# A change to a kernel

A Trainium2 kernel in Tile. Each change is traced through the code before it is run; then its result is given, and at the end why.

## The kernel

This version passes the check below.

~~~python
from contextlib import ExitStack
import concourse.bass as bass
import concourse.tile as tile
from concourse import mybir
from concourse._compat import with_exitstack
from concourse.bass import ts
F32 = mybir.dt.float32
I32 = mybir.dt.int32
AF = mybir.ActivationFunctionType
ALU = mybir.AluOpType
AX = mybir.AxisListType
EPS = 1e-5
@with_exitstack
def gated_xattn_moe_kernel(
    ctx: ExitStack,
    tc: tile.TileContext,
    x: bass.AP,
    ctxT: bass.AP,
    gates: bass.AP,
    wqT: bass.AP,
    wkT: bass.AP,
    bqk: bass.AP,
    rw1: bass.AP,
    rw2: bass.AP,
    w1: bass.AP,
    b1p: bass.AP,
    w2: bass.AP,
    b2: bass.AP,
    out: bass.AP,
):
    nc = tc.nc
    P = 128
    B, L, D = x.shape
    N = ctxT.shape[2]
    DQ = wqT.shape[1]
    R, E = rw2.shape
    I = w1.shape[2]
    T = B * L
    NT = T // P
    LT = L // P
    NN = N // P
    DC = D // P
    IC = I // P
    K = 2
    G = K * NT
    XS = (K * T - E) // P
    NS = E + XS
    SURE = (K * T) // P - E
    assert R == P and DQ == P and ctxT.shape[0] == P and L == N == D
    const = ctx.enter_context(tc.tile_pool(name="const", bufs=1))
    keep = ctx.enter_context(tc.tile_pool(name="keep", bufs=1))
    wpool = ctx.enter_context(tc.tile_pool(name="wpool", bufs=E))
    small = ctx.enter_context(tc.tile_pool(name="small", bufs=4))
    psum = ctx.enter_context(tc.tile_pool(name="psum", bufs=8, space=bass.MemoryType.PSUM))
    dram = ctx.enter_context(tc.tile_pool(name="dram", bufs=1, space=bass.MemoryType.DRAM))
    first = ExitStack()
    early = first.enter_context(tc.tile_pool(name="early", bufs=1))
    work = first.enter_context(tc.tile_pool(name="work", bufs=2))
    def bank(name):
        return psum.tile([P, 512], F32, tag="bank", name=name)
    rows = dram.tile([T, D], F32, name="rows")
    total = out.rearrange("b l d -> (b l) d")
    ctx_sb = early.tile([P, B, N], F32, name="ctx_sb")
    wq_sb = early.tile([P, DQ], F32, name="wq_sb")
    wk_sb = early.tile([P, DQ], F32, name="wk_sb")
    bqk_sb = const.tile([P, 2], F32, name="bqk_sb")
    tg = const.tile([P, 2], F32, name="tg")
    g_sb = const.tile([P, 2], F32, name="g_sb")
    rw1_sb = const.tile([P, DC, R], F32, name="rw1_sb")
    rw2_sb = const.tile([P, E], F32, name="rw2_sb")
    b1_sb = const.tile([P, E, IC], F32, name="b1_sb")
    acc = keep.tile([P, NT, D], F32, name="acc")
    gsum = keep.tile([P, E, D], F32, name="gsum")
    xv = x.rearrange("b (t p) d -> p (b t) d", p=P)
    nc.scalar.dma_start(out=wq_sb, in_=wqT)
    nc.scalar.dma_start(out=wk_sb, in_=wkT)
    for b in range(B):
        nc.sync.dma_start(out=ctx_sb[:, b, :], in_=ctxT[:, b, :])
        nc.scalar.dma_start(out=acc[:, b * LT : (b + 1) * LT, :], in_=xv[:, b * LT : (b + 1) * LT, :])
        if b == 0:
            nc.sync.dma_start(out=bqk_sb, in_=bqk)
    nc.scalar.dma_start(out=g_sb, in_=gates[0].partition_broadcast(P))
    nc.scalar.dma_start(out=rw1_sb, in_=rw1.rearrange("(c p) r -> p c r", p=P))
    nc.scalar.dma_start(out=rw2_sb, in_=rw2)
    nc.scalar.dma_start(out=b1_sb, in_=b1p)
    def weights(s, e):
        w1_sb = wpool.tile([P, DC, I], F32, tag="w1", name=f"w1_{s}")
        w2_sb = wpool.tile([P, IC, D], F32, tag="w2", name=f"w2_{s}")
        if isinstance(e, int):
            src1, src2 = w1[e], w2[e]
        else:
            src1, src2 = w1[bass.ds(e, 1)][0], w2[bass.ds(e, 1)][0]
        nc.sync.dma_start(out=w1_sb, in_=src1.rearrange("(c p) i -> p c i", p=P))
        nc.sync.dma_start(out=w2_sb, in_=src2.rearrange("(c p) d -> p c d", p=P))
        return w1_sb, w2_sb
    ones = const.tile([P, P], F32, name="ones")
    nc.vector.memset(ones, 1.0)
    halves = const.tile([P, 1], F32, name="halves")
    nc.vector.memset(halves, -0.5)
    def iota(shape, pattern, base, channel, name):
        t = const.tile(shape, F32, name=name)
        nc.gpsimd.iota(
            t, pattern=pattern, base=base, channel_multiplier=channel,
            allow_small_or_imprecise_dtypes=True,
        )
        return t
    row = iota([P, P], [[1, P]], 0, 0, "row")
    pid = iota([P, 1], [[0, 1]], 0, 1, "pid")
    ident = const.tile([P, P], F32, name="ident")
    nc.vector.tensor_scalar(ident, row, pid, None, ALU.is_equal)
    before = const.tile([P, P], F32, name="before")
    nc.vector.tensor_scalar(before, row, pid, None, ALU.is_gt)
    iota8 = iota([P, NT, E], [[0, NT], [1, E]], -E, 0, "iota8")
    slot_of = iota([P, G, NS], [[0, G], [1, NS]], 0, 0, "slot_of")
    token1 = iota([P, K, NT], [[0, K], [P, NT]], 1, 1, "token1")
    more = iota([P, E, E - 1], [[0, E], [P, E - 1]], P, 0, "more")
    extra = iota([P, XS, E], [[1, XS], [0, E]], 0, 0, "extra")
    jump = iota([P, E], [[-P, E]], (E - 1) * P, 0, "jump")
    apart = iota([P, 1], [[0, 1]], T + 1, 1, "apart")
    restart = const.tile([P, E, G], F32, name="restart")
    nc.vector.memset(restart, 1.0)
    nc.vector.memset(restart[:, :, 0:1], 0.0)
    nc.gpsimd.memset(gsum, 0.0)
    nc.scalar.activation(tg, g_sb, AF.Tanh)
    qT = early.tile([P, B * N], F32, name="qT")
    kT = early.tile([P, B * N], F32, name="kT")
    ctx_f = ctx_sb.rearrange("p b n -> p (b n)")
    def project(j):
        for dst, w, col in ((qT, wq_sb, 0), (kT, wk_sb, 1)):
            ps = bank(f"qk_{j}_{col}")
            nc.tensor.matmul(ps, lhsT=w, rhs=ctx_f[:, ts(j, 512)], start=True, stop=True)
            nc.scalar.activation(dst[:, ts(j, 512)], ps, AF.Identity, bias=bqk_sb[:, col : col + 1])
    def layernorm(b, name, xn):
        mv = small.tile([P, LT, 2], F32, tag="mv", name=f"mv_{name}")
        rstd = small.tile([P, LT], F32, tag="rstd", name=f"rstd_{name}")
        for t in range(LT):
            st = small.tile([P, 6], F32, tag="st", name=f"st_{name}_{t}")
            nc.vector.bn_stats(st, acc[:, b * LT + t, :])
            nc.vector.bn_aggr(mv[:, t, :], st)
        nc.vector.tensor_scalar(rstd, mv[:, :, 1], EPS, None, ALU.add)
        nc.gpsimd.tensor_tensor(rstd, rstd, halves.to_broadcast([P, LT]), ALU.pow)
        for t in range(LT):
            nc.vector.tensor_scalar(
                xn[:, t, :], acc[:, b * LT + t, :], mv[:, t, 0:1], rstd[:, t : t + 1], ALU.subtract, ALU.mult
            )
    def transposed(name, xn, dst):
        ps = bank(f"tr_{name}")
        for t in range(LT):
            for c in range(DC):
                nc.tensor.transpose(ps[:, c * L + t * P : c * L + (t + 1) * P], xn[:, t, ts(c, P)], ident)
        nc.scalar.copy(dst, ps.rearrange("p (c l) -> p c l", c=DC))
    rT = early.tile([P, T], F32, name="rT")
    atts, xnTs, pres = {}, {}, {}
    def scores(b):
        if (b * N) % 512 == 0:
            project(b * N // 512)
        en = bank(f"en_{b}")
        for m in range(NN):
            nc.tensor.matmul(
                en[:, ts(m, N)], lhsT=qT[:, b * N + m * P : b * N + (m + 1) * P],
                rhs=kT[:, ts(b, N)], start=True, stop=True,
            )
        nmax = small.tile([P, NN], F32, tag="nmax", name=f"nmax_{b}")
        nc.vector.tensor_reduce(
            nmax, en.rearrange("p (m n) -> p m n", m=NN), AX.X, ALU.max, negate=True
        )
        att = work.tile([P, NN, N], F32, tag="att", name=f"att_{b}")
        den = small.tile([P, NN], F32, tag="den", name=f"den_{b}")
        for m in range(NN):
            nc.scalar.activation(
                att[:, m, :], en[:, ts(m, N)], AF.Exp,
                bias=nmax[:, m : m + 1], accum_out=den[:, m : m + 1],
            )
        rden = small.tile([P, NN], F32, tag="rden", name=f"rden_{b}")
        nc.vector.reciprocal(rden, den)
        for m in range(NN):
            nc.vector.tensor_scalar(
                att[:, m, :], att[:, m, :], rden[:, m : m + 1], tg[:, 0:1], ALU.mult, ALU.mult
            )
        atts[b] = att
    def first_norm(b):
        xn = work.tile([P, LT, D], F32, tag="xn", name=f"xn_a{b}")
        layernorm(b, f"a{b}", xn)
        xnT = work.tile([P, NN, L], F32, tag="xnT", name=f"xnT_{b}")
        transposed(f"a{b}", xn, xnT)
        xnTs[b] = xnT
    def attend(b):
        att = atts.pop(b)
        pt = bank(f"pt_{b}")
        for m in range(NN):
            for n in range(NN):
                nc.tensor.transpose(
                    pt[:, n * N + m * P : n * N + (m + 1) * P], att[:, m, ts(n, P)], ident
                )
        attT = work.tile([P, NN, N], F32, tag="attT", name=f"attT_{b}")
        nc.scalar.copy(attT, pt.rearrange("p (n m) -> p n m", n=NN))
        po = bank(f"po_{b}")
        xnT = xnTs.pop(b)
        for t in range(LT):
            for n in range(NN):
                nc.tensor.matmul(
                    po[:, ts(t, N)], lhsT=xnT[:, n, ts(t, P)], rhs=attT[:, n, :],
                    start=(n == 0), stop=(n == NN - 1),
                )
        xb = acc[:, b * LT : (b + 1) * LT, :]
        nc.vector.tensor_tensor(xb, po.rearrange("p (t m) -> p t m", t=LT), xb, ALU.add)
        nc.sync.dma_start(
            out=total[b * L : (b + 1) * L, :].rearrange("(t p) d -> p t d", p=P), in_=xb
        )
    def second_norm(b):
        xn = work.tile([P, LT, D], F32, tag="xf", name=f"xn_f{b}")
        layernorm(b, f"f{b}", xn)
        nc.sync.dma_start(
            out=rows[b * L : (b + 1) * L, :].rearrange("(t p) d -> p t d", p=P), in_=xn
        )
        xT = work.tile([P, DC, L], F32, tag="xT", name=f"xT_{b}")
        transposed(f"f{b}", xn, xT)
        if b % 2 == 0:
            pres[b // 2] = bank(f"r_{b}")
        ps = pres[b // 2][:, ts(b % 2, L)]
        for c in range(DC):
            nc.tensor.matmul(
                ps, lhsT=rw1_sb[:, c, :], rhs=xT[:, c, :], start=(c == 0), stop=(c == DC - 1)
            )
    def logits(b):
        nc.scalar.activation(rT[:, ts(b, L)], pres[b // 2][:, ts(b % 2, L)], AF.Gelu)
        for t in range(b * LT, (b + 1) * LT):
            nc.tensor.matmul(lg[:, ts(t, E)], lhsT=rT[:, ts(t, P)], rhs=rw2_sb, start=True, stop=True)
    static = []
    scores(0)
    first_norm(0)
    scores(1)
    first_norm(1)
    attend(0)
    static.append(weights(0, 0))
    scores(2)
    first_norm(2)
    second_norm(0)
    attend(1)
    static.append(weights(1, 1))
    scores(3)
    first_norm(3)
    second_norm(1)
    attend(2)
    static.append(weights(2, 2))
    second_norm(2)
    attend(3)
    second_norm(3)
    lg = bank("lg")
    for b in range(B):
        logits(b)
    gb1 = const.tile([P, E, IC], F32, name="gb1")
    nc.scalar.activation(gb1, b1_sb, AF.Gelu)
    for e in range(3, E):
        static.append(weights(e, e))
    nc.sync.dma_start(out=gsum[0:1, :, :], in_=b2[None, :, :])
    def rt(name):
        return small.tile([P, NT, E], F32, tag=name, bufs=1, name=name)
    def col(name):
        return small.tile([P, NT, 1], F32, tag=name, bufs=1, name=name)
    def wide(a):
        return a.to_broadcast([P, NT, E])
    lgv = lg[:, 0 : NT * E].rearrange("p (t e) -> p t e", e=E)
    hot = keep.tile([P, E, K, NT], F32, name="hot")
    wgt = keep.tile([P, K, NT], F32, name="wgt")
    choice = keep.tile([P, K, NT], F32, name="choice")
    def top(k, left):
        mk, cand, ohk = col(f"m{k}"), rt(f"cand{k}"), rt(f"oh{k}")
        ik = choice[:, k, :].rearrange("p (t o) -> p t o", o=1)
        nc.vector.tensor_reduce(mk, left, AX.X, ALU.max)
        nc.vector.tensor_tensor(cand, left, wide(mk), ALU.is_equal)
        nc.vector.tensor_tensor(cand, cand, iota8, ALU.mult)
        nc.vector.tensor_reduce(ik, cand, AX.X, ALU.min)
        nc.vector.tensor_tensor(ohk, iota8, wide(ik), ALU.is_equal)
        return mk, ohk
    lmax, oh0 = top(0, lgv)
    prob = rt("prob")
    nc.vector.tensor_tensor(prob, lgv, wide(lmax), ALU.subtract)
    nc.scalar.activation(prob, prob, AF.Exp)
    left = rt("left")
    nc.vector.scalar_tensor_tensor(left, oh0, -2.0, prob, ALU.mult, ALU.add)
    p1, oh1 = top(1, left)
    for k, ohk in enumerate((oh0, oh1)):
        nc.vector.tensor_copy(hot[:, :, k, :], ohk.rearrange("p t e -> p e t"))
    hot_f = hot.rearrange("p e k t -> p e (k t)")
    hot_l = hot.rearrange("p e k t -> p (e k t)")
    cnt = small.tile([P, E], F32, tag="cnt", bufs=1, name="cnt")
    cntk = small.tile([P, E, K], F32, tag="cntk", bufs=1, name="cntk")
    nc.vector.tensor_reduce(cnt, hot_f, AX.X, ALU.add)
    pc = bank("pc")
    nc.tensor.matmul(pc[:, 0:E], lhsT=before, rhs=cnt, start=True, stop=True)
    nc.tensor.matmul(pc[:, E : 2 * E], lhsT=ones, rhs=cnt, start=True, stop=True)
    rank = early.tile([P, E, G], F32, name="rank")
    nc.vector.tensor_tensor_scan(
        rank.rearrange("p e g -> p (e g)"), restart.rearrange("p e g -> p (e g)"), hot_l, 0.0,
        ALU.mult, ALU.add,
    )
    nc.vector.tensor_reduce(cntk, hot, AX.X, ALU.add)
    nc.tensor.matmul(
        pc[:, 2 * E : 4 * E], lhsT=ones, rhs=cntk.rearrange("p e k -> p (e k)"), start=True, stop=True
    )
    act = small.tile([P, 2 * E], F32, tag="act", bufs=1, name="act")
    over = small.tile([P, E, E - 1], F32, tag="over", bufs=1, name="over")
    beyond = small.tile([P, E], F32, tag="beyond", bufs=1, name="beyond")
    upto = small.tile([P, E], F32, tag="upto", bufs=1, name="upto")
    leap = small.tile([P, E], F32, tag="leap", bufs=1, name="leap")
    nc.vector.tensor_tensor(
        over, pc[:, E : 2 * E].rearrange("p (e o) -> p e o", o=1).to_broadcast([P, E, E - 1]), more, ALU.is_gt
    )
    nc.vector.tensor_reduce(beyond, over, AX.X, ALU.add)
    nc.vector.tensor_tensor_scan(upto, ones[:, 0:E], beyond, 0.0, ALU.mult, ALU.add)
    nc.vector.tensor_tensor(leap, upto, beyond, ALU.subtract)
    nc.vector.scalar_tensor_tensor(leap, leap, float(P), jump, ALU.mult, ALU.add)
    def by_group(a):
        return a.rearrange("p (e o) -> p e o", o=1).to_broadcast([P, E, G])
    nc.vector.tensor_tensor(rank, rank, by_group(pc[:, 0:E]), ALU.add)
    far = early.tile([P, E, G], F32, name="far")
    nc.vector.scalar_tensor_tensor(
        far, rank, float(P), by_group(leap), ALU.is_gt, ALU.mult
    )
    nc.vector.tensor_tensor(far, far, rank, ALU.add)
    nc.vector.tensor_tensor(far, far, hot_f, ALU.mult)
    posf = small.tile([P, G], F32, tag="posf", bufs=1, name="posf")
    home = small.tile([P, G], F32, tag="home", bufs=1, name="home")
    pos = small.tile([P, G], I32, tag="pos", bufs=1, name="pos")
    q_of = small.tile([P, G], I32, tag="q_of", bufs=1, name="q_of")
    s_of = small.tile([P, G, 1], I32, tag="s_of", bufs=1, name="s_of")
    qf = small.tile([P, G], F32, tag="qf", bufs=1, name="qf")
    nc.vector.tensor_reduce(posf, far.rearrange("p e g -> p g e"), AX.X, ALU.add)
    nc.vector.tensor_scalar(
        home, choice.rearrange("p k t -> p (k t)"), float(P), float(E * P - 1), ALU.mult, ALU.add
    )
    nc.vector.tensor_tensor(pos, posf, home, ALU.add)
    nc.vector.tensor_scalar(
        s_of.rearrange("p g o -> p (g o)"), pos, P.bit_length() - 1, None, ALU.arith_shift_right
    )
    nc.vector.tensor_scalar(q_of, pos, P - 1, None, ALU.bitwise_and)
    nc.vector.tensor_copy(qf, q_of)
    nc.vector.tensor_scalar(act, pc[:, 2 * E : 4 * E], 0.5, None, ALU.is_gt)
    lsum = col("lsum")
    nc.vector.tensor_reduce(lsum, prob, AX.X, ALU.add)
    w0 = wgt[:, 0, :].rearrange("p (t o) -> p t o", o=1)
    w1v = wgt[:, 1, :].rearrange("p (t o) -> p t o", o=1)
    nc.vector.reciprocal(w0, lsum)
    nc.vector.tensor_scalar(w0, w0, tg[:, 1:2], None, ALU.mult)
    nc.vector.tensor_tensor(w1v, w0, p1, ALU.mult)
    put = early.tile([P, G, NS, 2], F32, name="put")
    pick = early.tile([P, G, NS], F32, name="pick")
    nc.vector.tensor_tensor(pick, slot_of, s_of.to_broadcast([P, G, NS]), ALU.is_equal)
    def by_slot(a):
        return a.rearrange("p k (t o) -> p (k t) o", o=1).to_broadcast([P, G, NS])
    nc.vector.tensor_tensor(put[:, :, :, 0], pick, by_slot(token1), ALU.mult)
    nc.vector.tensor_tensor(put[:, :, :, 1], pick, by_slot(wgt), ALU.mult)
    inv = bank("inv")
    for g in range(G):
        hq = work.tile([P, P], F32, tag="hq", bufs=4, name=f"hq_{g}")
        nc.vector.tensor_scalar(hq, row, qf[:, g : g + 1], None, ALU.is_equal)
        nc.tensor.matmul(
            inv[:, 0 : 2 * NS], lhsT=hq, rhs=put[:, g, :, :].rearrange("p s v -> p (s v)"),
            start=(g == 0), stop=(g == G - 1),
        )
    invv = inv[:, 0 : 2 * NS].rearrange("p (s v) -> p s v", v=2)
    take = keep.tile([P, NS], I32, name="take")
    give = keep.tile([P, NS], I32, name="give")
    padf = small.tile([P, NS], F32, tag="padf", bufs=1, name="padf")
    share = keep.tile([P, NS], F32, name="share")
    nc.vector.tensor_scalar(take, invv[:, :, 0], -1.0, 0.0, ALU.add, ALU.max)
    nc.vector.tensor_scalar(padf, invv[:, :, 0], 0.0, apart, ALU.is_equal, ALU.mult)
    nc.vector.scalar_tensor_tensor(give, invv[:, :, 0], -1.0, padf, ALU.add, ALU.add)
    nc.vector.tensor_copy(share, invv[:, :, 1])
    past = small.tile([1, XS, E], F32, tag="past", bufs=1, name="past")
    whof = small.tile([1, XS], F32, tag="whof", bufs=1, name="whof")
    who = keep.tile([1, XS + 1], I32, name="who")
    nc.vector.tensor_tensor(
        past, extra[0:1], upto[0:1, :].rearrange("p (o e) -> p o e", o=1).to_broadcast([1, XS, E]), ALU.is_ge
    )
    nc.vector.tensor_reduce(whof, past, AX.X, ALU.add)
    nc.vector.tensor_scalar(who[:, 0:XS], whof, float(E - 1), None, ALU.min)
    nc.vector.tensor_copy(who[:, XS : XS + 1], upto[0:1, E - 1 : E])
    first.close()
    slotp = ctx.enter_context(tc.tile_pool(name="slotp", bufs=3))
    def gather(s):
        xg = slotp.tile([P, D], F32, tag="xg", name=f"xg_{s}")
        nc.gpsimd.indirect_dma_start(
            out=xg, out_offset=None, in_=rows[:, :],
            in_offset=bass.IndirectOffsetOnAxis(ap=take[:, s : s + 1], axis=0),
        )
        ps = bank(f"xt_{s}")
        for c in range(DC):
            nc.tensor.transpose(ps[:, ts(c, P)], xg[:, ts(c, P)], ident)
        xs = slotp.tile([P, DC, P], F32, tag="xs", name=f"xs_{s}")
        nc.vector.tensor_copy(xs, ps[:, 0:D].rearrange("p (c l) -> p c l", c=DC))
        return xs
    def first_layer(s, w1_sb, bias, gbias, xs):
        hT = slotp.tile([P, IC, P], F32, tag="hT", name=f"hT_{s}")
        for h in range(2):
            ps = bank(f"h_{s}_{h}")
            for i in range(IC // 2):
                ch = h * (IC // 2) + i
                for c in range(DC):
                    nc.tensor.matmul(
                        ps[:, ts(i, P)], lhsT=w1_sb[:, c, ts(ch, P)], rhs=xs[:, c, :],
                        start=(c == 0), stop=(c == DC - 1),
                    )
                nc.scalar.activation(hT[:, ch, :], ps[:, ts(i, P)], AF.Gelu, bias=bias[:, ch : ch + 1])
            half = hT[:, h * (IC // 2) : (h + 1) * (IC // 2), :]
            nc.vector.tensor_tensor(
                half, half,
                gbias[:, h * (IC // 2) : (h + 1) * (IC // 2)].rearrange("p (i o) -> p i o", o=1)
                .to_broadcast([P, IC // 2, P]), ALU.subtract,
            )
        return hT
    def second_layer(s, w2_sb, hT):
        ps = bank(f"y_{s}")
        for i in range(IC):
            nc.tensor.matmul(ps[:, 0:D], lhsT=hT[:, i, :], rhs=w2_sb[:, i, :], start=(i == 0), stop=(i == IC - 1))
        ys = slotp.tile([P, D], F32, tag="ys", name=f"ys_{s}")
        nc.vector.tensor_scalar(ys, ps[:, 0:D], share[:, s : s + 1], None, ALU.mult)
        nc.gpsimd.indirect_dma_start(
            out=total[:, :], out_offset=bass.IndirectOffsetOnAxis(ap=give[:, s : s + 1], axis=0),
            in_=ys, in_offset=None, compute_op=ALU.add, bounds_check=T - 1, oob_is_err=False,
        )
    def bias_path(e):
        w2_sb = static[e][1]
        for c in range(IC):
            nc.vector.scalar_tensor_tensor(
                gsum[:, e, :], w2_sb[:, c, :], gb1[:, e, c : c + 1], gsum[:, e, :], ALU.mult, ALU.add
            )
    def constant_terms():
        both = keep.tile([P, K, D], F32, name="both")
        for k in range(K):
            for e in range(E):
                a = act[:, e * K + k : e * K + k + 1]
                if e == 0:
                    nc.vector.tensor_scalar(both[:, k, :], gsum[:, e, :], a, None, ALU.mult)
                else:
                    nc.vector.scalar_tensor_tensor(both[:, k, :], gsum[:, e, :], a, both[:, k, :], ALU.mult, ALU.add)
        ps = bank("cst")
        nc.tensor.matmul(ps, lhsT=ones, rhs=both.rearrange("p k d -> p (k d)"), start=True, stop=True)
        sums = keep.tile([P, K, D], F32, name="sums")
        nc.vector.tensor_copy(sums, ps.rearrange("p (k d) -> p k d", k=K))
        for t in range(NT):
            nc.vector.tensor_scalar(acc[:, t, :], sums[:, 0, :], wgt[:, 0, t : t + 1], None, ALU.mult)
            nc.vector.scalar_tensor_tensor(
                acc[:, t, :], sums[:, 1, :], wgt[:, 1, t : t + 1], acc[:, t, :], ALU.mult, ALU.add
            )
        nc.gpsimd.dma_start(
            out=total[0:T, :].rearrange("(t p) d -> p t d", p=P), in_=acc, accum_op=ALU.add
        )
    def dynamic(s):
        e = nc.sync.value_load(who[0:1, s - E : s - E + 1], min_val=0, max_val=E - 1)
        w1_sb, w2_sb = weights(s, e)
        bs = slotp.tile([P, IC], F32, tag="bs", name=f"bs_{s}")
        nc.sync.dma_start(out=bs, in_=b1p[:, bass.ds(e, 1), :].rearrange("p o i -> p (o i)"))
        gbs = slotp.tile([P, IC], F32, tag="gbs", name=f"gbs_{s}")
        nc.scalar.activation(gbs, bs, AF.Gelu)
        return w1_sb, w2_sb, bs, gbs
    pending = None
    for s in range(E + SURE):
        if s < E:
            w1_sb, w2_sb = static[s]
            bs, gbs = b1_sb[:, s, :], gb1[:, s, :]
        else:
            w1_sb, w2_sb, bs, gbs = dynamic(s)
        xs = gather(s)
        hT = first_layer(s, w1_sb, bs, gbs, xs)
        if pending is not None:
            second_layer(*pending)
        pending = (s, w2_sb, hT)
        if s < E:
            bias_path(s)
        if s == E + 2:
            constant_terms()
    second_layer(*pending)
    used = nc.values_load(who[0:1, XS : XS + 1], min_val=0, max_val=XS)
    for s in range(E + SURE, NS):
        w1_sb, w2_sb, bs, gbs = dynamic(s)
        xs = gather(s)
        with tc.If(used > s - E):
            hT = first_layer(s, w1_sb, bs, gbs, xs)
            second_layer(s, w2_sb, hT)
def kernel(**inputs):
    import numpy as np
    import concourse.bacc as bacc
    from concourse.bass_utils import run_bass_kernel_spmd
    a = {k: np.asarray(v) for k, v in inputs.items()}
    E, I = a["L0_ffn_b1"].shape
    laid_out = {
        "x": a["x"],
        "ctxT": a["ctx_1024"].transpose(2, 0, 1),
        "gates": np.concatenate([a["g_xattn"], a["g_ffn"]]).reshape(1, 2),
        "wqT": a["L0_xattn_Wq"].T,
        "wkT": a["L0_xattn_Wk"].T,
        "bqk": np.stack([a["L0_xattn_bq"], a["L0_xattn_bk"]], axis=1),
        "rw1": a["L0_ffn_rw1"],
        "rw2": a["L0_ffn_rw2"],
        "w1": a["L0_ffn_w1"],
        "b1p": a["L0_ffn_b1"].reshape(E, I // 128, 128).transpose(2, 0, 1),
        "w2": a["L0_ffn_w2"],
        "b2": a["L0_ffn_b2"],
    }
    nc = bacc.Bacc("TRN2", target_bir_lowering=False, num_devices=1)
    arrays, args = {}, []
    for name, v in laid_out.items():
        v = np.ascontiguousarray(v)
        arrays[f"in_{name}"] = v
        args.append(nc.dram_tensor(f"in_{name}", v.shape, mybir.dt.from_np(v.dtype), kind="ExternalInput").ap())
    args.append(nc.dram_tensor("out_0", a["x"].shape, F32, kind="ExternalOutput").ap())
    with tile.TileContext(nc) as tc:
        gated_xattn_moe_kernel(tc, *args)
    r = run_bass_kernel_spmd(nc, [arrays], core_ids=[0])
    return r.results[0]["out_0"]
~~~

## The check

Each version is built for the chip and then run in the instruction-level simulator with its race detector on. The run must end, and the outputs must be finite and agree with the reference within bounds. A version can fail by a data race, a semaphore race, a deadlock, NaN or inf, wrong values, a read of memory that it has not written, or a refusal by the build. The simulator fills memory that was never written with NaN and refuses most reads of bytes that still belong to an earlier tile. Tile gives a tile its slot at its first write; tiles of one tag take their slots in the order in which the code first writes them, while other ready work may be reordered; a deadlock over slots is found when the kernel is built.

## Change 1, to the kernel above

~~~diff
--- before.py
+++ after.py
@@ -51,11 +51,11 @@
     keep = ctx.enter_context(tc.tile_pool(name="keep", bufs=1))
     wpool = ctx.enter_context(tc.tile_pool(name="wpool", bufs=E))
     small = ctx.enter_context(tc.tile_pool(name="small", bufs=4))
-    psum = ctx.enter_context(tc.tile_pool(name="psum", bufs=8, space=bass.MemoryType.PSUM))
     dram = ctx.enter_context(tc.tile_pool(name="dram", bufs=1, space=bass.MemoryType.DRAM))
     first = ExitStack()
     early = first.enter_context(tc.tile_pool(name="early", bufs=1))
     work = first.enter_context(tc.tile_pool(name="work", bufs=2))
+    psum = first.enter_context(tc.tile_pool(name="psum", bufs=8, space=bass.MemoryType.PSUM))
     def bank(name):
         return psum.tile([P, 512], F32, tag="bank", name=name)
     rows = dram.tile([T, D], F32, name="rows")
@@ -83,16 +83,22 @@
     nc.scalar.dma_start(out=rw1_sb, in_=rw1.rearrange("(c p) r -> p c r", p=P))
     nc.scalar.dma_start(out=rw2_sb, in_=rw2)
     nc.scalar.dma_start(out=b1_sb, in_=b1p)
-    def weights(s, e):
-        w1_sb = wpool.tile([P, DC, I], F32, tag="w1", name=f"w1_{s}")
-        w2_sb = wpool.tile([P, IC, D], F32, tag="w2", name=f"w2_{s}")
+    def room(s):
+        return (
+            wpool.tile([P, DC, I], F32, tag="w1", name=f"w1_{s}"),
+            wpool.tile([P, IC, D], F32, tag="w2", name=f"w2_{s}"),
+        )
+    def fill(tiles, e):
         if isinstance(e, int):
             src1, src2 = w1[e], w2[e]
         else:
             src1, src2 = w1[bass.ds(e, 1)][0], w2[bass.ds(e, 1)][0]
-        nc.sync.dma_start(out=w1_sb, in_=src1.rearrange("(c p) i -> p c i", p=P))
-        nc.sync.dma_start(out=w2_sb, in_=src2.rearrange("(c p) d -> p c d", p=P))
-        return w1_sb, w2_sb
+        nc.sync.dma_start(out=tiles[0], in_=src1.rearrange("(c p) i -> p c i", p=P))
+        nc.sync.dma_start(out=tiles[1], in_=src2.rearrange("(c p) d -> p c d", p=P))
+    def weights(s, e):
+        tiles = room(s)
+        fill(tiles, e)
+        return tiles
     ones = const.tile([P, P], F32, name="ones")
     nc.vector.memset(ones, 1.0)
     halves = const.tile([P, 1], F32, name="halves")
@@ -368,66 +374,97 @@
     nc.vector.tensor_scalar(padf, invv[:, :, 0], 0.0, apart, ALU.is_equal, ALU.mult)
     nc.vector.scalar_tensor_tensor(give, invv[:, :, 0], -1.0, padf, ALU.add, ALU.add)
     nc.vector.tensor_copy(share, invv[:, :, 1])
-    past = small.tile([1, XS, E], F32, tag="past", bufs=1, name="past")
+    past = keep.tile([P, XS, E + 1], F32, name="past")
     whof = small.tile([1, XS], F32, tag="whof", bufs=1, name="whof")
     who = keep.tile([1, XS + 1], I32, name="who")
+    nc.vector.memset(past[:, :, 0:1], 1.0)
     nc.vector.tensor_tensor(
-        past, extra[0:1], upto[0:1, :].rearrange("p (o e) -> p o e", o=1).to_broadcast([1, XS, E]), ALU.is_ge
-    )
-    nc.vector.tensor_reduce(whof, past, AX.X, ALU.add)
+        past[:, :, 1:], extra, upto.rearrange("p (o e) -> p o e", o=1).to_broadcast([P, XS, E]), ALU.is_ge
+    )
+    nc.vector.tensor_reduce(whof, past[0:1, :, 1:], AX.X, ALU.add)
     nc.vector.tensor_scalar(who[:, 0:XS], whof, float(E - 1), None, ALU.min)
     nc.vector.tensor_copy(who[:, XS : XS + 1], upto[0:1, E - 1 : E])
     first.close()
     slotp = ctx.enter_context(tc.tile_pool(name="slotp", bufs=3))
+    ps_x = ctx.enter_context(tc.tile_pool(name="ps_x", bufs=2, space=bass.MemoryType.PSUM))
+    ps_h = ctx.enter_context(tc.tile_pool(name="ps_h", bufs=4, space=bass.MemoryType.PSUM))
+    ps_y = ctx.enter_context(tc.tile_pool(name="ps_y", bufs=2, space=bass.MemoryType.PSUM))
+    bsel = slotp.tile([P, XS, IC], F32, tag="bsel", bufs=1, name="bsel")
+    gbsel = slotp.tile([P, XS, IC], F32, tag="gbsel", bufs=1, name="gbsel")
+    def biases():
+        sel = slotp.tile([P, XS, E], F32, tag="sel", bufs=1, name="sel")
+        nc.vector.tensor_tensor(sel, past[:, :, 0:E], past[:, :, 1:], ALU.subtract)
+        for dst, src in ((bsel, b1_sb), (gbsel, gb1)):
+            each = slotp.tile([P, XS, IC, E], F32, tag="each", bufs=1, name="each")
+            for s in range(XS):
+                nc.vector.tensor_tensor(
+                    each[:, s, :, :], src.rearrange("p e i -> p i e"),
+                    sel[:, s, :].rearrange("p (o e) -> p o e", o=1).to_broadcast([P, IC, E]), ALU.mult,
+                )
+            nc.vector.tensor_reduce(dst, each, AX.X, ALU.add)
+    xgs, xss, slot_w = {}, {}, {}
     def gather(s):
-        xg = slotp.tile([P, D], F32, tag="xg", name=f"xg_{s}")
+        if s >= NS:
+            return
+        xg = xgs[s] = xgs.get(s) or slotp.tile([P, D], F32, tag="xg", bufs=4, name=f"xg_{s}")
         nc.gpsimd.indirect_dma_start(
             out=xg, out_offset=None, in_=rows[:, :],
             in_offset=bass.IndirectOffsetOnAxis(ap=take[:, s : s + 1], axis=0),
         )
-        ps = bank(f"xt_{s}")
+    def transposed_rows(s):
+        return slotp.tile([P, DC, P], F32, tag="xs", name=f"xs_{s}") if s < NS else None
+    def hidden(s):
+        return slotp.tile([P, IC, P], F32, tag="hT", name=f"hT_{s}")
+    def turn(s, xs):
+        if s >= NS:
+            return
+        xg = xgs.pop(s)
+        ps = ps_x.tile([P, 512], F32, tag="xt", name=f"xt_{s}")
         for c in range(DC):
             nc.tensor.transpose(ps[:, ts(c, P)], xg[:, ts(c, P)], ident)
-        xs = slotp.tile([P, DC, P], F32, tag="xs", name=f"xs_{s}")
         nc.vector.tensor_copy(xs, ps[:, 0:D].rearrange("p (c l) -> p c l", c=DC))
-        return xs
-    def first_layer(s, w1_sb, bias, gbias, xs):
-        hT = slotp.tile([P, IC, P], F32, tag="hT", name=f"hT_{s}")
-        for h in range(2):
-            ps = bank(f"h_{s}_{h}")
-            for i in range(IC // 2):
-                ch = h * (IC // 2) + i
-                for c in range(DC):
-                    nc.tensor.matmul(
-                        ps[:, ts(i, P)], lhsT=w1_sb[:, c, ts(ch, P)], rhs=xs[:, c, :],
-                        start=(c == 0), stop=(c == DC - 1),
-                    )
-                nc.scalar.activation(hT[:, ch, :], ps[:, ts(i, P)], AF.Gelu, bias=bias[:, ch : ch + 1])
-            half = hT[:, h * (IC // 2) : (h + 1) * (IC // 2), :]
-            nc.vector.tensor_tensor(
-                half, half,
-                gbias[:, h * (IC // 2) : (h + 1) * (IC // 2)].rearrange("p (i o) -> p i o", o=1)
-                .to_broadcast([P, IC // 2, P]), ALU.subtract,
-            )
-        return hT
-    def second_layer(s, w2_sb, hT):
-        ps = bank(f"y_{s}")
+        xss[s] = xs
+    def first_layer(s, hT):
+        w1_sb = slot_w[s][0]
+        xs = xss.pop(s)
+        if s < E:
+            bias, gbias = b1_sb[:, s, :], gb1[:, s, :]
+        else:
+            bias, gbias = bsel[:, s - E, :], gbsel[:, s - E, :]
+        for ch in range(IC):
+            ps = ps_h.tile([P, 512], F32, tag="h", name=f"h_{s}_{ch}")
+            for c in range(DC):
+                nc.tensor.matmul(
+                    ps[:, 0:P], lhsT=w1_sb[:, c, ts(ch, P)], rhs=xs[:, c, :],
+                    start=(c == 0), stop=(c == DC - 1),
+                )
+            nc.scalar.activation(hT[:, ch, :], ps[:, 0:P], AF.Gelu, bias=bias[:, ch : ch + 1])
+            if ch % 4 == 3:
+                part = slice(ch - 3, ch + 1)
+                nc.vector.tensor_tensor(
+                    hT[:, part, :], hT[:, part, :],
+                    gbias[:, part].rearrange("p (i o) -> p i o", o=1).to_broadcast([P, 4, P]), ALU.subtract,
+                )
+    def second_layer(s, hT):
+        w2_sb = slot_w[s][1]
+        ps = ps_y.tile([P, 512], F32, tag="y", name=f"y_{s}")
         for i in range(IC):
             nc.tensor.matmul(ps[:, 0:D], lhsT=hT[:, i, :], rhs=w2_sb[:, i, :], start=(i == 0), stop=(i == IC - 1))
         ys = slotp.tile([P, D], F32, tag="ys", name=f"ys_{s}")
         nc.vector.tensor_scalar(ys, ps[:, 0:D], share[:, s : s + 1], None, ALU.mult)
         nc.gpsimd.indirect_dma_start(
-            out=total[:, :], out_offset=bass.IndirectOffsetOnAxis(ap=give[:, s : s + 1], axis=0),
+            out=total, out_offset=bass.IndirectOffsetOnAxis(ap=give[:, s : s + 1], axis=0),
             in_=ys, in_offset=None, compute_op=ALU.add, bounds_check=T - 1, oob_is_err=False,
         )
     def bias_path(e):
-        w2_sb = static[e][1]
+        w2_sb = slot_w[e][1]
         for c in range(IC):
             nc.vector.scalar_tensor_tensor(
                 gsum[:, e, :], w2_sb[:, c, :], gb1[:, e, c : c + 1], gsum[:, e, :], ALU.mult, ALU.add
             )
-    def constant_terms():
-        both = keep.tile([P, K, D], F32, name="both")
+    sums = slotp.tile([P, K, D], F32, tag="sums", bufs=1, name="sums")
+    def constant_sums():
+        both = slotp.tile([P, K, D], F32, tag="both", bufs=1, name="both")
         for k in range(K):
             for e in range(E):
                 a = act[:, e * K + k : e * K + k + 1]
@@ -435,50 +472,69 @@
                     nc.vector.tensor_scalar(both[:, k, :], gsum[:, e, :], a, None, ALU.mult)
                 else:
                     nc.vector.scalar_tensor_tensor(both[:, k, :], gsum[:, e, :], a, both[:, k, :], ALU.mult, ALU.add)
-        ps = bank("cst")
+        ps = ps_y.tile([P, 512], F32, tag="y", name="cst")
         nc.tensor.matmul(ps, lhsT=ones, rhs=both.rearrange("p k d -> p (k d)"), start=True, stop=True)
-        sums = keep.tile([P, K, D], F32, name="sums")
         nc.vector.tensor_copy(sums, ps.rearrange("p (k d) -> p k d", k=K))
-        for t in range(NT):
-            nc.vector.tensor_scalar(acc[:, t, :], sums[:, 0, :], wgt[:, 0, t : t + 1], None, ALU.mult)
-            nc.vector.scalar_tensor_tensor(
-                acc[:, t, :], sums[:, 1, :], wgt[:, 1, t : t + 1], acc[:, t, :], ALU.mult, ALU.add
-            )
-        nc.gpsimd.dma_start(
-            out=total[0:T, :].rearrange("(t p) d -> p t d", p=P), in_=acc, accum_op=ALU.add
-        )
-    def dynamic(s):
-        e = nc.sync.value_load(who[0:1, s - E : s - E + 1], min_val=0, max_val=E - 1)
-        w1_sb, w2_sb = weights(s, e)
-        bs = slotp.tile([P, IC], F32, tag="bs", name=f"bs_{s}")
-        nc.sync.dma_start(out=bs, in_=b1p[:, bass.ds(e, 1), :].rearrange("p o i -> p (o i)"))
-        gbs = slotp.tile([P, IC], F32, tag="gbs", name=f"gbs_{s}")
-        nc.scalar.activation(gbs, bs, AF.Gelu)
-        return w1_sb, w2_sb, bs, gbs
+    def constant_rows(t):
+        nc.vector.tensor_scalar(acc[:, t, :], sums[:, 0, :], wgt[:, 0, t : t + 1], None, ALU.mult)
+        nc.vector.scalar_tensor_tensor(
+            acc[:, t, :], sums[:, 1, :], wgt[:, 1, t : t + 1], acc[:, t, :], ALU.mult, ALU.add
+        )
+        nc.gpsimd.dma_start(out=total[ts(t, P), :], in_=acc[:, t, :], accum_op=ALU.add)
+    def expert(s):
+        return nc.sync.value_load(who[0:1, s - E : s - E + 1], min_val=0, max_val=E - 1)
+    for s in range(E):
+        slot_w[s] = static[s]
+    FIX = E + SURE
+    gather(0)
+    gather(1)
+    turn(0, transposed_rows(0))
     pending = None
-    for s in range(E + SURE):
-        if s < E:
-            w1_sb, w2_sb = static[s]
-            bs, gbs = b1_sb[:, s, :], gb1[:, s, :]
-        else:
-            w1_sb, w2_sb, bs, gbs = dynamic(s)
-        xs = gather(s)
-        hT = first_layer(s, w1_sb, bs, gbs, xs)
+    for s in range(FIX):
+        gather(s + 2)
+        if s > 0:
+            turn(s + 1, transposed_rows(s + 1))
+        if s >= E:
+            slot_w[s] = weights(s, expert(s))
+        if s == FIX - 1:
+            slot_w[FIX] = weights(FIX, expert(FIX))
+            slot_w[FIX + 1] = weights(FIX + 1, expert(FIX + 1))
+        hT = hidden(s)
+        first_layer(s, hT)
         if pending is not None:
             second_layer(*pending)
-        pending = (s, w2_sb, hT)
+        pending = (s, hT)
+        if s == 0:
+            turn(1, transposed_rows(1))
         if s < E:
             bias_path(s)
-        if s == E + 2:
-            constant_terms()
-    second_layer(*pending)
+        if s == 2:
+            biases()
+        if s == E:
+            constant_sums()
+        if s >= E:
+            constant_rows(s - E)
     used = nc.values_load(who[0:1, XS : XS + 1], min_val=0, max_val=XS)
-    for s in range(E + SURE, NS):
-        w1_sb, w2_sb, bs, gbs = dynamic(s)
-        xs = gather(s)
-        with tc.If(used > s - E):
-            hT = first_layer(s, w1_sb, bs, gbs, xs)
-            second_layer(s, w2_sb, hT)
+    for s in range(FIX, NS + 1):
+        if s + 2 < NS:
+            slot_w[s + 2] = room(s + 2)
+        if s < NS:
+            here = transposed_rows(s + 1), hidden(s)
+            with tc.If(used > s - E) as more_slots:
+                if s + 2 < NS:
+                    with tc.If(used > s + 2 - E):
+                        fill(slot_w[s + 2], expert(s + 2))
+                gather(s + 2)
+                turn(s + 1, here[0])
+                first_layer(s, here[1])
+                second_layer(*pending)
+            with more_slots.Else():
+                with tc.If(used > s - E - 1):
+                    second_layer(*pending)
+            pending = (s, here[1])
+        else:
+            with tc.If(used > s - E - 1):
+                second_layer(*pending)
 def kernel(**inputs):
     import numpy as np
     import concourse.bacc as bacc
~~~

### Trace

1. Hunks in order.
- `psum` (8 banks, tag "bank") moves into `first`, so it closes with `early` and `work`.
- `weights` splits into `room` (the `tile()` calls) and `fill` (the DMAs); tags w1 and w2 are unchanged.
- `past` becomes a keep tile `[P, XS, E + 1]` with a column of ones; `whof` reads row 0, columns 1 onward.
- New pools ps_x (2), ps_h (4) and ps_y (2); new tiles `bsel`, `gbsel`, `sel`, `each`; `xg` gets bufs=4; `xs`, `hT` and `ys` stay at 3.
- Gather, transpose, first and second layer become a software pipeline over dicts `xgs`, `xss`, `slot_w`.
- `constant_terms` splits into `constant_sums` and eight `constant_rows`.
- The tail becomes `If`/`Else` with nested `If`s, running to `NS + 1`.

2. Sizes. `en` fills a 512-column bank with NN blocks of N, so N = L = D = 256 is the fit, with B = 4, T = 1024, NT = 8 and G = 16. The input shapes are not printed; `iota8` and the old half-bank loop suggest E = 8 and IC = 8. Then XS = 2040 // 128 = 15, NS = 23, SURE = 8, FIX = 16. `constant_rows(s - E)` runs for s = 8..15, giving t = 0..7, which is exactly NT rows.

3. PSUM space. Is any `bank` call left after `first.close()`? The old users were gather, both layers and `cst`. All now use ps_x, ps_h or ps_y, at 2 + 4 + 2 = 8 banks of 2 KiB. `inv` and `pc` are last read before the close (`share`, `act`). The budget is met exactly.

4. SBUF. wpool is 8 × 16 KiB = 128 KiB. slotp is about xg 4, xs 3, hT 12, ys 3, each 3.75, sums 2, both 2 and 1.4 for the selectors, near 31 KiB. keep loses `both` and `sums` (4 KiB) and gains 540 bytes. The second phase sits near 190 KiB against the roughly 208 KiB the Trainium skill's SBUF page gives as usable. The first phase shrinks.

5. `past`. Is `upto` equal on all partitions? It comes from `lhsT=ones`, so each partition holds the totals. `extra` is `[P, XS, E]` with channel multiplier 0. Column 0 is memset and columns 1..8 come from the compare, so all nine are written. With x = 4 and upto = 2, 4, 5, ..., the compare gives 1, 1, 0, ...; shifted minus unshifted is 0, 0, 1, 0, ..., one at index 2, and `whof` is 2. An unused slot gives an all-zero `sel`, but its result is never executed. Values agree.

6. `biases`. `each[:, s]` is `[P, IC, E]`, multiplied from the permuted `b1_sb` or `gb1` with a broadcast row; the reduce over E gives `[P, XS, IC]`. The operands are fp32 SBUF on VectorE, with at most three free dims. `each` has bufs=1 and is written again only after the first reduce; that reduce is traced before the second tile's writes. It runs at s = 2; `bsel` is first read at s = 8. `gbsel` selects Gelu(b1) exactly, since the other terms are zeros.

7. The static pipeline, first trips. Before the loop: xg_0, xg_1, xs_0. s = 0: xg_2; first_layer(0) pops xs_0; turn(1). s = 1: xg_3, turn(2), first_layer(1), second_layer(0). s = 2: xg_4 takes xg_0's slot, whose reader turn(0) was traced earlier. Middle, s = 8: w1_8 and w2_8 reuse slot 0, whose readers first_layer(0), second_layer(0) and bias_path(0) are all earlier. s = 15: weights 15, 16, 17 need the slots of 7, 8 and 9; second_layer(9) was traced at s = 10. `hT_s` needs `hT_{s-3}`, last read at s − 2. No slot cycle appears.

8. PSUM use inside a slot. `h` has four banks; each chunk has its own tile, an accumulation of two matmuls started at c = 0, then one ScalarE read. Eight chunks pass through four slots with readers directly behind. `cst` follows `y_7` on tag y; both have immediate VectorE readers. No two of these groups share a bank at once.

9. DRAM accumulates. The Trainium skill's DMA page says overlapping accumulating DMAs lose additions unless the earlier semaphore is waited for. `constant_rows` and the scatters both name `total`; the scatter covers all of it, so each row DMA overlaps it and Tile tracks the write-after-write. The change of `total[:, :]` to `total` leaves the range the same. `acc[:, t, :]` is rewritten after its earlier readers by the same tracking.

10. The dynamic tail. s = 16: `used > 8` fills w_18 (if used > 10), gathers 18, turns 17, then runs first_layer(16) and second_layer(15). `Else` runs second_layer(15) if used > 7, always true since used ≥ 8. With used = 9: s = 17 takes `Else`, where used > 8 runs second_layer(16). For s = 18 both conditions are false. s = 22: gather(24) and turn(23, None) return early. s = 23: used > 14 runs second_layer(22). Each used slot is added once.

11. Is everything read in an `If` written when that `If` runs? xg_18 is written under used > 8 and read under used > 9; w_18 is written under used > 10, which is also the condition of its first reader at s = 18; hT_s is written under used > s − 8 and read under the same. All implications hold.

12. Does `xg` differ from the others? `room`, `transposed_rows` and `hidden` are called outside the `If`, while `xgs.get(s) or slotp.tile(...)` makes xg_18..xg_22 inside it, and nothing pre-fills `xgs`. Their reader is in the next `If`. Since a slot is given at the first write, inside an `If` for all four kinds, the call's place does not by itself change the slot. Whether a tile created in a conditional is closed at its end is not stated; the Trainium skill does not say. This stays the open risk.

13. `second_layer` is traced in both branches, so names `y_15` and `ys_15` occur twice. `Else` directly follows its `If`. The load of `who` in the nested `If` is bounded by the clamp to E − 1.

14. Weighing. Values, spaces, slots and conditions close. The riskiest new access is turn(18) reading an xg created in the previous conditional; the order closes through `xgs.pop(s)` under an implied condition and the first-write slot rule. The forecast is a pass, with a build refusal or stale read over that tile's scope as the alternative.

Verdict before the run: it passes the check (chance of passing: 55 in 100).

### Result

The version passed the check.

## Why change 1 passed

A near version deadlocked:

~~~text
DeadlockException: Deadlock detected!
Tile xg_19_1941 (needed by I-1926, BassTileConditionalBlock from kernel.py::521) is waiting for a slot of tag 'xg' of pool 'slotp' (bufs=4); only 2 of that tag's slots are held (by xg_17_1739, xg_18_1868), but this control-flow block can't start until as many are free as its body uses.
If the tiles on a line above must be live at the same time, raise bufs= for their tag or give some of them another tag.
  line 561, in kernel: with tile.TileContext(nc) as tc:
~~~

From that version to this one (the hunks that bear on the fault; 5 others are left out):

~~~diff
--- before.py
+++ after.py
@@ -407,11 +407,14 @@
         if s >= NS:
             return
-        xg = slotp.tile([P, D], F32, tag="xg", bufs=4, name=f"xg_{s}")
+        xg = xgs[s] = xgs.get(s) or slotp.tile([P, D], F32, tag="xg", bufs=4, name=f"xg_{s}")
         nc.gpsimd.indirect_dma_start(
             out=xg, out_offset=None, in_=rows[:, :],
             in_offset=bass.IndirectOffsetOnAxis(ap=take[:, s : s + 1], axis=0),
         )
-        xgs[s] = xg
-    def turn(s):
+    def transposed_rows(s):
+        return slotp.tile([P, DC, P], F32, tag="xs", name=f"xs_{s}") if s < NS else None
+    def hidden(s):
+        return slotp.tile([P, IC, P], F32, tag="hT", name=f"hT_{s}")
+    def turn(s, xs):
         if s >= NS:
             return
@@ -515,21 +516,24 @@
             constant_rows(s - E)
     used = nc.values_load(who[0:1, XS : XS + 1], min_val=0, max_val=XS)
-    def rest(s, pending):
-        if s == NS:
-            second_layer(*pending)
-            return
-        with tc.If(used > s - E) as more_slots:
-            if s + 2 < NS:
-                slot_w[s + 2] = room(s + 2)
-                with tc.If(used > s + 2 - E):
-                    fill(slot_w[s + 2], expert(s + 2))
-            gather(s + 2)
-            turn(s + 1)
-            hT = first_layer(s)
-            second_layer(*pending)
-            rest(s + 1, (s, hT))
-        with more_slots.Else():
-            second_layer(*pending)
-    rest(FIX, pending)
+    for s in range(FIX, NS + 1):
+        if s + 2 < NS:
+            slot_w[s + 2] = room(s + 2)
+        if s < NS:
+            here = transposed_rows(s + 1), hidden(s)
+            with tc.If(used > s - E) as more_slots:
+                if s + 2 < NS:
+                    with tc.If(used > s + 2 - E):
+                        fill(slot_w[s + 2], expert(s + 2))
+                gather(s + 2)
+                turn(s + 1, here[0])
+                first_layer(s, here[1])
+                second_layer(*pending)
+            with more_slots.Else():
+                with tc.If(used > s - E - 1):
+                    second_layer(*pending)
+            pending = (s, here[1])
+        else:
+            with tc.If(used > s - E - 1):
+                second_layer(*pending)
 def kernel(**inputs):
     import numpy as np
~~~

The risk is slot supply for the conditional tail. Per the message, a control-flow block cannot start "until as many are free as its body uses".

The near version called `rest(s + 1, (s, hT))` inside its own `If`. The block for s = 16 gathers xg_18. The block nested in it, for s = 17, gathers xg_19 and, if deeper blocks count, also xg_20 to xg_22. That makes four wanted, while xg_17 and xg_18 hold two of the four `xg` slots. Likely xg_17 stays held because its reader lies in the outer block that is still open, and xg_18 because it is read in the block that waits. The message does not print the body's count.

The flat `for s in range(FIX, NS + 1):` prevents this. Each `If` closes before the next, its body makes only xg_{s+2}, and xg_{s+1} alone should be carried in from the block before. `here = transposed_rows(s + 1), hidden(s)` and `room(s + 2)` make the xs, hT and weight tiles that cross blocks outside them; xg_{s+2} crosses to the next block too, but is still made inside its `If`.

The flat form stays correct because the conditions imply one another in one direction: `used > s - E` for a later s implies it for the earlier ones. The `Else`, or the last block when every slot is used, flushes the pending slot once under `used > s - E - 1`.

On a chip. No chip run of this version is shown, and a pass in the simulator leaves that open.

The trace in hindsight. The forecast was right. Steps 10 and 11 decided the values: rerunning used = 9 gives second_layer(15) in the s = 16 block, second_layer(16) in the s = 17 `Else`, then nothing. The sums in steps 2, 4 and 7 recount correctly. Missing is a count of slots at the start of each tail block: step 7 covers only the static loop, and step 12 asks about an xg tile's scope, not how many slots are free. Step 2 infers the shapes; the message's xg_17, xg_18 and xg_19 fit FIX = 16. Step 12 leaves the scope of a tile made in a conditional open, and the pass settles that for the builder and simulator.

To carry over. When Tile conditionals are chained for a pipeline, count for each tag whose tiles cross from one block to the next the slots still held when a block starts, including those of tiles made before an enclosing open block and last read in it, plus those its body makes, against `bufs`. Then check that each later block's condition implies the condition of its inputs' writers.
